# Normalized decay mixing with residual, plus a top-2 routed mixture of experts

A Trainium2 kernel in raw Bass, and a series of changes to it. Each change is traced through the code, then its result is given.

The kernel normalizes row tiles, multiplies them by a decay matrix on the tensor engine, adds the result into `xs` and stores it group by group, while a top-2 routing table is built. It then loops over super-blocks of up to five gathered row tiles of one expert and splits the hidden dimension into seven chunks. Per step the tensor engine computes up products into `ab`, ACT applies Silu, the vector engine multiplies the halves into `g`, and the transposed `g` passes through `gT_ps` into down products that accumulate in `out_ps`. Operands are split into high and low parts, and the `silu`, `g`, `gT` and `y` buffers reuse the bytes of `xs`. Every order between engines comes from counting semaphores such as `g_ready`, `ab_full` and `gT_ready`, some of which start with a credit.

## The inputs

The reference program's inputs, by name, type and shape:

~~~text
L0_attn_x: float32 [2, 1024, 512]
L0_attn_weight: float32 [2, 512]
L0_attn_bias: float32 [512]
L0_attn_decay_value: float32 [2, 1]
L0_ffn_gate_w: float32 [512, 8]
L0_ffn_w1: float32 [8, 512, 1792]
L0_ffn_w2: float32 [8, 1792, 512]
L0_ffn_w3: float32 [8, 512, 1792]
~~~

## The kernel

This version passes the check below. Parts that the changes do not touch are left out, as marked.

~~~python
from contextlib import ExitStack
import concourse.bass as bass
from concourse import mybir
F32 = mybir.dt.float32
F32R = mybir.dt.float32r
I32 = mybir.dt.int32
U32 = mybir.dt.uint32
ALU = mybir.AluOpType
ACT = mybir.ActivationFunctionType
AX_X = mybir.AxisListType.X
ds = bass.ds
P = 128
TOP_K = 2
EPS = 1e-5
TPS = 5
RAW_BUF = [0, 1, 2, 0, 1, 2, 1]
W13_BUF = [0, 1, 2, 0, 1, 2, 3]
W2_BUF = [0, 1, 2, 0, 1, 2, 3]
def reuse_distance(bufs):
    n = len(bufs)
    return [next(d for d in range(1, n + 1) if bufs[(c - d) % n] == bufs[c]) for c in range(n)]
def decay_moe_kernel(nc, x, weight, bias, decay_value, gate_w, w1, w2, w3, out):
    B, S, D = x.shape
    T = B * S
    E, _, M = w1.shape
    NT = T // P
    DC = D // P
    MC = M // len(RAW_BUF)
    NCH = M // MC
    MP = MC // P
    SLOTS = TPS * P
    NS = (TOP_K * T + E * (SLOTS - 1)) // SLOTS
    NST = NS + 1
    NTAB = NST * TPS
    G = 4
    NG = NT // G
    NKT = TOP_K * NT
    PICK = 8
    MAX_SB = -(-T // SLOTS)
    W13 = DC * 2 * MC
    W2E = MP * D
    RAW_DIST, W2_DIST = map(reuse_distance, (RAW_BUF, W2_BUF))
    def w2_used(k):
        q, r = divmod(k, NCH)
        return q * (NCH - 1) + r + 1 if r < NCH - 1 else (q + 1) * (NCH - 1) + 1
    RAW_CREDIT = 1 + max(RAW_DIST[n % NCH] - n - 1 for n in range(2, NCH + 2))
    USED_CREDIT = 1 + max(-w2_used(n - W2_DIST[n % NCH]) for n in range(1, NCH + 1))
    DECAY_CREDIT = 2
    XN_CREDIT = 16
    BASE_CREDIT = 4
    G_CREDIT = 2
    GT_CREDIT = 1
    Y_CREDIT = 1
# ... lines 54 to 56 left out
    xn_dram = nc.dram_tensor("xn_rows", (T + P, D), F32).ap()
    xn_tiles = xn_dram[0:T, :].rearrange("(t p) d -> t p d", p=P)
    ctx = ExitStack()
    with ctx:
        ctx.enter_context(nc.allow_non_contiguous_dma(reason="small vectors"))
        at = [nc.sbuf_base + (-nc.sbuf_base) % 64]
        def place(name, shape, dt, offset=None):
            size = 4
            for n in shape[1:]:
                size *= n
            if offset is None:
                offset = at[0]
                at[0] += size + (-size) % 64
            return nc.alloc_sbuf_tensor_at(name, shape, dt, offset=offset)
        raw_at, raw = [], []
        for b in range(3):
# ... lines 73 to 80 left out
        w2_hi, w2_lo = [], []
        for b in range(4):
            w2_at.append(at[0])
            w2_hi.append(place(f"w2_hi{b}", [P, W2E], F32R))
            w2_lo.append(place(f"w2_lo{b}", [P, W2E], F32R))
        o = w2_at[1]
        power = [place(f"power{k}", [P, D], F32, o + 4 * D * k) for k in range(2)]
        w1_row = place("w1_row", [P, D], F32, o + 8 * D)
        bias_row = place("bias_row", [P, D], F32, o + 12 * D)
        decay = place("decay", [P, DC, D], F32, o + 16 * D)
        zeros = place("zeros", [P, D], F32, o + (16 + 4 * DC) * D)
        diagonal = place("diagonal", [P, D], F32, o + (20 + 4 * DC) * D)
        ones_row = place("ones_row", [P, D], F32, o + (24 + 4 * DC) * D)
        assert (28 + 4 * DC) * D <= at[0] - o
        x_at = at[0]
        xs = place("xs", [P, NT, D], F32)
        o = x_at
        silu, g, gT_hi, gT_lo, y = [], [], [], [], []
        for j in range(2):
            silu.append(place(f"silu{j}", [P, MC], F32, o)); o += 4 * MC
        for j in range(TPS):
            g.append(place(f"g{j}", [P, MC], F32, o)); o += 4 * MC
        for j in range(TPS):
            gT_hi.append(place(f"gT_hi{j}", [P, MP, P], F32R, o)); o += 4 * MC
            gT_lo.append(place(f"gT_lo{j}", [P, MP, P], F32R, o)); o += 4 * MC
        assert o <= x_at + 4 * (NT - G) * D
        o = x_at + 4 * (NT - TPS) * D
        for j in range(TPS):
            y.append(place(f"y{j}", [P, D], F32, o)); o += 4 * D
        xg_at = at[0]
        xg = [place(f"x_rows{j}", [P, D], F32) for j in range(TPS)]
        xT_at = at[0]
        xT_hi = [place(f"xT_hi{j}", [P, DC, P], F32R) for j in range(TPS)]
        xT_lo = [place(f"xT_lo{j}", [P, DC, P], F32R) for j in range(TPS)]
        pick_tile = place("pick_tile", [P, NKT, 2, NTAB], F32, xT_at)
        logitsT = place("logitsT", [P, T], F32, xT_at)
        assert T <= TPS * 2 * D
        xn = [place(f"xn{q}", [P, D], F32, xg_at + 4 * D * q) for q in range(G)]
        assert G <= TPS and NKT * 2 * NTAB <= TPS * 2 * D
        xnT = place("xnT", [P, NT, DC, P], F32, w13_at[2])
        assert NT * D <= 4 * W13
# ... lines 122 to 135 left out
        w0_col = place("w0_col", [P, DC], F32)
        gate = place("gate", [P, DC, E], F32)
        stats = place("stats", [P, NT, 6], F32)
        mv = place("mv", [P, NT, 2], F32)
# ... lines 140 to 144 left out
        R = [place(f"route{n}", [P, NT, E], F32) for n in range(8)]
        V = [place(f"route_v{n}", [P, NT], F32) for n in range(8)]
        C = [place(f"count{n}", [P, E], F32) for n in range(8)]
        Q = [place(f"sb_tab{n}", [P, NST, E], F32) for n in range(3)]
# ... lines 149 to 163 left out
        def psum(name):
            return ctx.enter_context(nc.psum_tensor(name, [P, D], F32))
        ab = [psum(f"ab{b}") for b in range(2)]
        gT_ps = psum("gT_ps")
        out_ps = [psum(f"out_ps{j}") for j in range(TPS)]
        decay_ps = [gT_ps, out_ps[TPS - 1]]
        logitsT_ps = [out_ps[1], out_ps[2]]
        logits = out_ps[0][:, 0:NT * E]
# ... lines 172 to 174 left out
        def sem(name):
            return ctx.enter_context(nc.semaphore(name))
# ... lines 177 to 211 left out
        hi2_done = sem("hi2_done")
        lo13_done = sem("lo13_done")
        lo2_done = sem("lo2_done")
        chunk_used = sem("chunk_used")
        ids_copied = sem("ids_copied")
        gathered = [sem(f"gathered{j}") for j in range(TPS)]
        xT_full = sem("xT_full")
        xT_hi_done = sem("xT_hi_done")
        xT_ready = sem("xT_ready")
        ab_full = sem("ab_full")
        silu_ready = sem("silu_ready")
        g_ready = sem("g_ready")
        gT_full = sem("gT_full")
        gT_hi_done = sem("gT_hi_done")
        gT_ready = sem("gT_ready")
        out_full = sem("out_full")
        y_ready = sem("y_ready")
        y_added = sem("y_added")
        TURN_AT = [(0, 1)] + [(n,) for n in range(2, TPS)] + [()]
        NT_ROW, EXPERT_ROW = 0, 1
        def tiles_of(eng, s):
            return eng.value_load(tab[0:1, NT_ROW, ds(s, 1)], min_val=0, max_val=TPS)
        def expert_of(eng, s):
            return eng.value_load(tab[0:1, EXPERT_ROW, ds(s, 1)], min_val=0, max_val=E - 1)
        def for_tiles(eng, nt, body, between=None):
            for j in reversed(range(TPS)):
                if j:
                    with eng.If(nt > j):
                        body(j)
                else:
                    body(j)
                if between:
                    between(TPS - 1 - j)
        def bc(ap, shape):
            return ap.to_broadcast(shape)
        block = ctx.enter_context(nc.Block())
        @block.sync
        def _(sp):
            sp.dma_start(dv[:, :], decay_value.rearrange("k a -> a k").to_broadcast([P, 2])).then_inc(dv_loaded, 16)
            sp.dma_start(w1_row[:, :], weight[1:2, :].to_broadcast([P, D])).then_inc(w1_loaded, 16)
            for n in range(NG):
                sp.dma_start(xs[:, n * G:(n + 1) * G, :], x_tiles[n]).then_inc(x_loaded[n], 16)
                if n == 0:
                    sp.dma_start(w0_col[:, :], weight[0, :].rearrange("(k p) -> p k", p=P)).then_inc(w0_loaded, 16)
                    sp.dma_start(gate[:, :, :], gate_w.rearrange("(k p) e -> p k e", p=P)).then_inc(gate_loaded, 16)
                    sp.dma_start(bias_row[:, :], bias.rearrange("(a d) -> a d", a=1).to_broadcast([P, D]))\
                        .then_inc(bias_loaded, 16)
            with sp.Fori(0, NG) as i:
                for q in range(G):
                    sp.wait_ge(xn_ready, i * G + q + 1)
                    sp.dma_start(xn_tiles[ds(i * G + q, 1)].rearrange("a p d -> (a p) d"),
                                 xn[q][:, :]).then_inc(xn_stored[q], 16)
            sp.wait_ge(tab_ready, 1)
            def load_chunk(expert, c, buf):
                w13_dst = raw[buf][:, 0:W13].rearrange("p (k h m) -> p k h m", k=DC, h=2)
                for h, w in enumerate((w1, w3)):
                    src = w[ds(expert, 1), :, c * MC:(c + 1) * MC].rearrange("a (k p) m -> (a p) k m", p=P)
                    sp.dma_start(w13_dst[:, :, h, :], src).then_inc(raw_loaded[buf], 16)
                src = w2[ds(expert, 1), c * MC:(c + 1) * MC, :].rearrange("a (k p) d -> (a p) k d", p=P)
                sp.dma_start(raw[buf][:, W13:W13 + W2E].rearrange("p (k d) -> p k d", k=MP), src)\
                    .then_inc(raw_loaded[buf], 16)
# ... lines 273 to 287 left out
        def _(pool):
# ... lines 289 to 322 left out
            def base_group(i, *stored):
                for q in range(G):
                    pool.wait_ge(decay_out_ready, i * G + (q + 1 + DECAY_CREDIT))
                    xt = xs[:, ds(i * G + q, 1), :].rearrange("p a d -> p (a d)")
                    pool.tensor_tensor(xt, xt, decay_out[q][:, :], ALU.add).then_inc(base_ready, 1)
                pool.wait_ge(base_ready, i * G + (G + BASE_CREDIT))
                pool.dma_start(out_tiles[ds(i, 1)].rearrange("a p q d -> (a p) q d"),
                               xs[:, ds(i * G, G), :]).then_inc(*stored)
            with pool.Fori(0, NG - 1) as i:
                base_group(i, base_stored, 16)
            def lo2(c, s, n):
                pool.wait_ge(hi2_done, s * NCH + (n + 1))
                pool.tensor_tensor(w2_lo[W2_BUF[c]][:, :], raw[RAW_BUF[c]][:, W13:W13 + W2E],
                                   w2_hi[W2_BUF[c]][:, :].bitcast(F32), ALU.subtract).then_inc(lo2_done, 1)
            def gather(s):
                pool.tensor_copy(gather_ids[:, :], ids[:, ds(s * TPS, TPS)]).then_inc(ids_copied, 1)
                pool.reg_add(copies, copies, 1)
                for j in reversed(range(TPS)):
                    pool.wait_ge(spare_stored, 32)
                    pool.wait_ge(ids_copied, copies)
                    pool.indirect_dma_start(xg[j][:, :], None, xn_dram,
                                            bass.IndirectOffsetOnAxis(ap=gather_ids[:, j:j + 1], axis=0))\
                        .then_inc(gathered[j], 16)
# ... lines 346 to 356 left out
            with pool.Fori(0, NS) as s:
                nt = tiles_of(pool, s)
                with pool.If(nt > 0):
                    for n in range(1, NCH + 1):
# ... lines 361 to 364 left out
                        if n == 1:
                            with pool.If(s > 0):
                                pool.wait_ge(y_added, added)
                            pool.tensor_copy(scatter_ids[:, :], ids[:, ds(s * TPS, TPS)]).then_inc(ids_copied, 1)
                            pool.reg_add(copies, copies, 1)
                            pool.wait_ge(ids_copied, copies)
                    def add(j):
                        pool.reg_add(computed, computed, 1)
                        pool.reg_add(added, added, 16)
                        pool.wait_ge(spare_stored, 32)
                        pool.wait_ge(y_ready, computed)
                        pool.indirect_dma_start(out, bass.IndirectOffsetOnAxis(ap=scatter_ids[:, j:j + 1], axis=0),
                                                y[j][:, :], None, compute_op=ALU.add).then_inc(y_added, 16)
# ... lines 378 to 380 left out
        def _(act):
            act.wait_ge(consts_ready, 12)
            def turned_out(t, q):
                act.wait_ge(xnT_full, t + 1)
                act.activation(xnT[:, ds(t, 1), :, :].rearrange("p a k t -> p (a k t)"), ab[q % 2][:, :], ACT.Copy)\
                    .then_inc(xnT_ready, 1)
            def root(n):
                act.wait_ge(var_ready, n + 1)
                act.activation(sd[:, n * G:(n + 1) * G], mv[:, n * G:(n + 1) * G, 1], ACT.Sqrt,
                               bias=eps[:, 0:1]).then_inc(sd_ready, 1)
            act.activation(scrap[:, 7:8], eps[:, 0:1], ACT.Sqrt)
            root(0)
            for n in range(NG):
                for q in range(G):
                    turned_out(n * G + q, q)
                if n + 1 < NG:
                    root(n + 1)
                else:
                    act.wait_ge(base_ready, 1)
                    act.activation(scrap[:, 6:7], scrap[:, 5:6], ACT.Exp)
                act.wait_ge(logitsT_full, n + 1)
                act.activation(logitsT[0:E, n * G * P:(n + 1) * G * P], logitsT_ps[n % 2][0:E, :], ACT.Copy)\
                    .then_inc(logitsT_ready, 1)
            act.wait_ge(shifted_ready, 1)
            act.activation(R[1][:, :, :], R[0][:, :, :], ACT.Exp).then_inc(exp_ready, 1)
            act.wait_ge(y_ready, Y_CREDIT)
            act.activation(scrap[:, 4:5], scrap[:, 3:4], ACT.Silu)
            def decayed_out(i, q):
                act.wait_ge(decay_full, i * G + q + 1)
                act.wait_ge(base_ready, i * G + (q + 1 - G + BASE_CREDIT))
                act.activation(decay_out[q][:, :], decay_ps[q % 2][:, :], ACT.Copy).then_inc(decay_out_ready, 1)
            with act.Fori(0, NG - 1) as i:
                for q in range(G):
                    decayed_out(i, q)
            def hi13(s, n, h):
                c = n % NCH
                b = RAW_BUF[c]
                loads = sum(RAW_BUF[m % NCH] == b for m in range(n + 1))
                act.wait_ge(raw_loaded[b], s * (48 * RAW_BUF.count(b)) + 48 * loads)
                part = slice(h * W13 // 2, (h + 1) * W13 // 2)
                act.activation(w13_hi[W13_BUF[c]][:, part], raw[b][:, part], ACT.Copy).then_inc(hi13_done, 1)
            def hi2(s, n):
                c = n % NCH
                if n:
                    act.wait_ge(chunk_used, s * (NCH - 1) + (w2_used(n - W2_DIST[c]) + USED_CREDIT))
                act.activation(w2_hi[W2_BUF[c]][:, :], raw[RAW_BUF[c]][:, W13:W13 + W2E], ACT.Copy)\
                    .then_inc(hi2_done, 1)
            def turn_hi(s, n):
                j = TPS - 1 - n
                act.wait_ge(xT_full, s * TPS + (n + 1))
                act.activation(xT_hi[j][:, :, :].rearrange("p k t -> p (k t)"), ab[j % 2][:, :], ACT.Copy)\
                    .then_inc(xT_hi_done, 1)
            for h in range(2):
                hi13(0, 0, h)
            hi2(0, 0)
            act.wait_ge(table_full, 1)
            for h in range(2):
                hi13(0, 1, h)
            for q in range(G):
                decayed_out(NG - 1, q)
            for n in range(TPS):
                turn_hi(0, n)
            act.wait_ge(base_stored, 16 * (NG - 1))
            units = act.alloc_register("act_units")
            turned = act.alloc_register("act_turned")
            tiles = act.alloc_register("act_tiles")
            for r in (units, turned, tiles):
                act.reg_mov(r, 0)
            with act.Fori(0, NS) as s:
                nt = tiles_of(act, s)
                with act.If(nt > 0):
                    for step in range(NCH + 1):
                        def unit(j):
                            if step > 0:
                                act.reg_add(turned, turned, 1)
                                act.wait_ge(gT_full, turned)
                                act.activation(gT_hi[j][:, :, :].rearrange("p k t -> p (k t)"),
                                               gT_ps[:, 0:MC], ACT.Copy).then_inc(gT_hi_done, 1)
                            if step < NCH:
                                act.reg_add(units, units, 1)
                                act.wait_ge(ab_full, units)
                                act.activation(silu[j % 2][:, :], ab[j % 2][:, 0:MC], ACT.Silu)\
                                    .then_inc(silu_ready, 1)
                        def split(place):
                            if step == NCH:
                                for n in TURN_AT[place]:
                                    turn_hi(s + 1, n)
                            elif place == TPS - 1:
                                for h in range(2):
                                    hi13(s, step + 2, h)
                                hi2(s, step + 1)
                        for_tiles(act, nt, unit, split)
                    def result(j):
                        act.reg_add(tiles, tiles, 1)
                        act.wait_ge(out_full, tiles)
                        act.wait_ge(last_base_stored, 16)
                        act.wait_ge(ids_copied, s * 2 + 2)
                        act.activation(y[j][:, :], out_ps[j][:, :], ACT.Copy,
                                       scale=slot_w[:, ds(s * TPS + j, 1)]).then_inc(y_ready, 1)
                    for_tiles(act, nt, result)
        @block.vector
        def _(dve):
            steps = [0]
            def step_of(ins):
                steps[0] += 1
                ins.then_inc(dve_step, 1)
                return steps[0]
            def chain(ins):
                dve.wait_ge(dve_step, step_of(ins))
            dve.memset(scrap[:, 8:9], 0.0).then_inc(decay_out_ready, DECAY_CREDIT)
            dve.memset(scrap[:, 9:10], 0.0).then_inc(lo13_done, RAW_CREDIT)
            dve.memset(scrap[:, 10:11], 0.0).then_inc(g_ready, G_CREDIT)
            dve.memset(scrap[:, 11:12], 0.0).then_inc(gT_ready, GT_CREDIT)
            for q in range(G):
# ... lines 495 to 498 left out
            for k in range(2):
                last = dve.tensor_tensor_scan(power[k][:, :], bc(dv[:, k:k + 1], [P, D]), diagonal[:, :], 0.0,
                                              ALU.mult, ALU.add)
            chain(last)
            dve.wait_ge(w1_loaded, 16)
            for k in range(DC):
                n = D - k * P
                last = dve.tensor_tensor(decay[:, k, 0:n], power[1][:, 0:n], w1_row[:, k * P:D], ALU.mult)
            chain(last)
            def variances(n):
                dve.wait_ge(x_loaded[n], 16)
                tiles = range(n * G, (n + 1) * G)
                done = [step_of(dve.bn_stats(stats[:, t, :], xs[:, t, :])) for t in tiles]
                for t, count in zip(tiles, done):
                    dve.wait_ge(dve_step, count)
                    last = dve.bn_aggr(mv[:, t, :], stats[:, t, :])
                last.then_inc(var_ready, 1)
            def normalize(n):
                part = slice(n * G, (n + 1) * G)
                dve.wait_ge(var_ready, n + 1)
                dve.wait_ge(sd_ready, n + 1)
                chain(dve.reciprocal(rs[:, part], sd[:, part]))
                chain(dve.scalar_tensor_tensor(nt1[:, part], mv[:, part, 1], EPS, rs[:, part], ALU.add, ALU.mult))
                chain(dve.scalar_tensor_tensor(nt1[:, part], nt1[:, part], -0.5, rs[:, part], ALU.mult, ALU.mult))
                chain(dve.scalar_tensor_tensor(rstd[:, part], nt1[:, part], 1.5, rs[:, part], ALU.add, ALU.mult))
                for q in range(G):
                    t = n * G + q
# ... lines 526 to 541 left out
            def over_e(v):
                return bc(v[:, :].unsqueeze(2), te)
            def by_e(v):
                return bc(v[:, :].unsqueeze(1), te)
            dve.wait_ge(logits_full, NG)
            lg = logits.rearrange("p (t e) -> p t e", e=E)
# ... lines 548 to 615 left out
            for k, hot in enumerate((4, 6)):
                last = step_of(dve.tensor_tensor(R[3 + 2 * k][:, :, :], R[hot][:, :, :], rank[:, :, :], ALU.mult))
            dve.wait_ge(dve_step, last)
            for k in range(TOP_K):
                last = step_of(dve.tensor_reduce(slot_f[:, k, :], R[3 + 2 * k][:, :, :], AX_X, ALU.add))
            dve.wait_ge(dve_step, last)
            chain(dve.tensor_copy(slot_i[:, :, :], slot_f[:, :, :]))
            lanes = P - 1
# ... lines 624 to 628 left out
            for k in range(TOP_K):
                for t in range(0, NT, PICK):
                    part, kt = slice(t, t + PICK), slice(k * NT + t, k * NT + t + PICK)
                    lane_shape, tile_shape = [P, PICK, P], [P, PICK, NTAB]
                    def along(v):
                        return bc(v.unsqueeze(2), tile_shape)
                    chain(dve.tensor_tensor(pick_tile[:, kt, 0, :], bc(lane_iota[:, 0:NTAB].unsqueeze(1), tile_shape),
                                            along(tile_f[:, k, part]), ALU.is_equal))
                    chain(dve.tensor_tensor(pick_tile[:, kt, 1, :], pick_tile[:, kt, 0, :],
                                            along(top_w[:, k, part]), ALU.mult))
                    dve.tensor_tensor(pick_tile[:, kt, 0, :], pick_tile[:, kt, 0, :],
                                      along(token1[:, part]), ALU.mult)
                    dve.tensor_tensor(pick_lane[:, kt, :], bc(lane_iota[:, :].unsqueeze(1), lane_shape),
                                      bc(lane_f[:, k, part].unsqueeze(2), lane_shape),
                                      ALU.is_equal).then_inc(pick_ready, 1)
            def lo13(c, s, n, h):
                part = slice(h * W13 // 2, (h + 1) * W13 // 2)
                dve.wait_ge(hi13_done, s * (2 * NCH) + (2 * n + h + 1))
                ins = dve.tensor_tensor(w13_lo[W13_BUF[c]][:, part], raw[RAW_BUF[c]][:, part],
                                        w13_hi[W13_BUF[c]][:, part].bitcast(F32), ALU.subtract)
                if h == 1:
                    ins.then_inc(lo13_done, 1)
# ... lines 651 to 657 left out
            for n in range(2):
                for h in range(2):
                    lo13(n, 0, n, h)
            def turn_lo(s, n):
                j = TPS - 1 - n
                dve.wait_ge(xT_hi_done, s * TPS + (n + 1))
                dve.tensor_tensor(xT_lo[j][:, :, :].rearrange("p k t -> p (k t)"), ab[j % 2][:, :],
                                  xT_hi[j][:, :, :].rearrange("p k t -> p (k t)").bitcast(F32),
                                  ALU.subtract).then_inc(xT_ready, 1)
            for n in range(TPS):
                turn_lo(0, n)
            units = dve.alloc_register("dve_units")
            turned = dve.alloc_register("dve_turned")
            dve.reg_mov(units, 0)
            dve.reg_mov(turned, 0)
            with dve.Fori(0, NS) as s:
                nt = tiles_of(dve, s)
                with dve.If(nt > 0):
                    for step in range(NCH + 1):
                        def unit(j):
                            if step > 0:
                                dve.reg_add(turned, turned, 1)
                                dve.wait_ge(gT_hi_done, turned)
                                dve.tensor_tensor(gT_lo[j][:, :, :].rearrange("p k t -> p (k t)"),
                                                  gT_ps[:, 0:MC],
                                                  gT_hi[j][:, :, :].rearrange("p k t -> p (k t)").bitcast(F32),
                                                  ALU.subtract).then_inc(gT_ready, 1)
                            if step < NCH:
                                dve.reg_add(units, units, 1)
                                dve.wait_ge(silu_ready, units)
                                dve.tensor_tensor(g[j][:, :], ab[j % 2][:, MC:2 * MC], silu[j % 2][:, :],
                                                  ALU.mult).then_inc(g_ready, 1)
                        def split(place):
                            n = step + 2
                            if step == NCH:
                                for n in TURN_AT[place]:
                                    turn_lo(s + 1, n)
                            elif place == TPS - 1:
                                for h in range(2):
                                    lo13(n % NCH, s, n, h)
                        for_tiles(dve, nt, unit, split)
        @block.tensor
        def _(pe):
            def turn(dst, src, *done):
                for k in range(DC):
                    last = pe.transpose(dst[:, k * P:(k + 1) * P], src[:, k * P:(k + 1) * P], ident[:, :])
                last.then_inc(*done)
            pe.wait_ge(consts_ready, 12)
            pe.wait_ge(gate_loaded, 16)
            def turn_xn(t):
                pe.wait_ge(xn_ready, t + 1)
                if t >= 2:
                    pe.wait_ge(xnT_ready, t - 1)
                turn(ab[t % 2], xn[t % G], xnT_full, 1)
            def turn_logits(n):
                pe.wait_ge(logitsT_ready, n + 1)
                for t in range(n * G, (n + 1) * G):
                    last = pe.transpose(logits[:, t * E:(t + 1) * E], logitsT[0:E, t * P:(t + 1) * P],
                                        ident[0:E, 0:E])
                last.then_inc(logits_full, 1)
            for n in range(NG):
                for t in range(n * G, (n + 1) * G):
# ... lines 720 to 723 left out
                for k in range(DC):
                    last = pe.matmul(logitsT_ps[n % 2][0:E, :].rearrange("e (q t) -> e q t", q=G), gate[:, k, :],
                                     xnT[:, n * G:(n + 1) * G, k, :], start=(k == 0), stop=(k == DC - 1))
                last.then_inc(logitsT_full, 1)
            turn_logits(NG - 1)
            pe.wait_ge(decay_ready, DC)
            def decay_product(t):
                pe.wait_ge(decay_out_ready, t - 1 + DECAY_CREDIT)
                for k in range(DC):
                    last = pe.matmul(decay_ps[t % 2][:, k * P:D], xnT[:, t, k, :], decay[:, k, 0:D - k * P],
                                     start=(k == 0), stop=(k == DC - 1), skip_group_check=True)
                last.then_inc(decay_full, 1)
            PREFIX_AT, TABLE_AT = 3, NT - G
            for t in range(PREFIX_AT):
# ... lines 738 to 744 left out
            for kt in range(NKT):
                pe.wait_ge(pick_ready, kt // PICK + 1)
                last = pe.matmul(table_ps, pick_lane[:, kt, :],
                                 pick_tile[:, kt, :, :].rearrange("p a n -> p (a n)"),
                                 start=(kt == 0), stop=(kt == NKT - 1))
            last.then_inc(table_full, 1)
            for t in range(TABLE_AT, NT):
                decay_product(t)
            def turn_rows(s, n):
                j = TPS - 1 - n
                pe.wait_ge(gathered[j], s * 16 + 16)
                if n >= 2:
                    pe.wait_ge(xT_ready, s * TPS + (n - 1))
                turn(ab[j % 2], xg[j], xT_full, 1)
            for n in range(TPS):
                turn_rows(0, n)
            before_last = pe.alloc_register("before_last")
            all_g = pe.alloc_register("all_g")
            all_gT = pe.alloc_register("all_gT")
            this_gT = pe.alloc_register("this_gT")
            tiles = pe.alloc_register("tiles")
            for r, start in ((before_last, G_CREDIT - 1), (all_g, G_CREDIT), (all_gT, GT_CREDIT),
                             (this_gT, GT_CREDIT + 1), (tiles, Y_CREDIT)):
                pe.reg_mov(r, start)
            def turn_g(j):
                pe.wait_ge(gT_ready, all_gT)
                for k in range(MP):
                    last = pe.transpose(gT_ps[:, k * P:(k + 1) * P], g[j][:, k * P:(k + 1) * P], ident[:, :])
                last.then_inc(gT_full, 1)
                pe.reg_add(all_gT, all_gT, 1)
            def up(c, j):
                w_hi, w_lo = w13_hi[W13_BUF[c]], w13_lo[W13_BUF[c]]
                pe.wait_ge(g_ready, before_last)
                n = 0
                for k in range(DC):
                    part = slice(k * 2 * MC, (k + 1) * 2 * MC)
                    for lhs, rhs in ((xT_hi, w_hi), (xT_hi, w_lo), (xT_lo, w_hi)):
                        last = pe.matmul(ab[j % 2][:, :], lhs[j][:, k, :], rhs[:, part],
                                         start=(n == 0), stop=(n == 3 * DC - 1))
                        n += 1
                last.then_inc(ab_full, 1)
                pe.reg_add(before_last, before_last, 1)
                pe.reg_add(all_g, all_g, 1)
            def down(c, j):
                v_hi, v_lo = w2_hi[W2_BUF[c]], w2_lo[W2_BUF[c]]
                pe.wait_ge(gT_ready, this_gT)
                pe.reg_add(this_gT, this_gT, 1)
                n = 0
                for k in range(MP):
                    part = slice(k * D, (k + 1) * D)
                    for lhs, rhs in ((gT_hi, v_hi), (gT_hi, v_lo), (gT_lo, v_hi)):
                        last = pe.matmul(out_ps[j][:, :], lhs[j][:, k, :], rhs[:, part],
                                         start=(c == 0 and n == 0),
                                         stop=(c == NCH - 1 and n == 3 * MP - 1))
                        n += 1
                if c == NCH - 1:
                    last.then_inc(out_full, 1)
                    pe.reg_add(tiles, tiles, 1)
                elif j == 0:
                    last.then_inc(chunk_used, 1)
            with pe.Fori(0, NS) as s:
                nt = tiles_of(pe, s)
                with pe.If(nt > 0):
                    for step in range(NCH):
                        pe.wait_ge(g_ready, all_g)
                        pe.wait_ge(lo13_done, s * NCH + (step + 1 + RAW_CREDIT))
                        if step == 0:
                            pe.wait_ge(xT_ready, s * TPS + TPS)
                        def unit(j):
                            if step > 0:
                                turn_g(j)
                            up(step, j)
                        for_tiles(pe, nt, unit)
                        if step > 0:
                            pe.wait_ge(lo2_done, s * NCH + (step + RAW_CREDIT))
                            if step == 1:
                                pe.wait_ge(y_ready, tiles)
                            for_tiles(pe, nt, lambda j: down(step - 1, j))
                    pe.wait_ge(g_ready, all_g)
                    pe.wait_ge(lo2_done, s * NCH + (NCH + RAW_CREDIT))
                    def finish(place):
                        if place:
                            tile = TPS - place
                            with pe.If(nt > tile):
                                down(NCH - 1, tile)
                        for n in TURN_AT[place]:
                            turn_rows(s + 1, n)
                    for_tiles(pe, nt, turn_g, finish)
                    down(NCH - 1, 0)
_INS = ['L0_attn_x', 'L0_attn_weight', 'L0_attn_bias', 'L0_attn_decay_value', 'L0_ffn_gate_w',
        'L0_ffn_w1', 'L0_ffn_w2', 'L0_ffn_w3']
def kernel(**inputs):
    import numpy as _np
    import concourse.bacc as _bacc
    from concourse import mybir as _mybir
    from concourse.bass_utils import run_bass_kernel_spmd as _run
    nc = _bacc.Bacc("TRN2", target_bir_lowering=False, num_devices=1)
    arrays, args = {}, []
    for name in _INS:
        a = _np.ascontiguousarray(inputs[name])
        arrays[f"in_{name}_dram"] = a
        args.append(nc.dram_tensor(f"in_{name}_dram", a.shape, _mybir.dt.from_np(a.dtype), kind="ExternalInput").ap())
    B, S, D = inputs['L0_attn_x'].shape
    out = nc.dram_tensor("out_0_dram", (B * S + 128, D), _mybir.dt.from_np(_np.dtype('float32')),
                         kind="ExternalOutput").ap()
    decay_moe_kernel(nc, *args, out)
    r = _run(nc, [arrays], core_ids=[0])
    return r.results[0]["out_0_dram"][:B * S].reshape(B, S, D)
~~~

## The check

Each version is built for the chip and then run in the instruction-level simulator with its race detector on. The run must end, and the outputs must be finite and agree with the reference within bounds. A version can fail by a data race (a PSUM bank conflict among them), a semaphore race, a deadlock, NaN or inf, wrong values, a read of memory that it has not written, or a refusal by the build. The simulator fills memory that was never written with NaN and refuses most reads of bytes that still belong to an earlier tile.

## Change 1, to the kernel above

~~~diff
--- before.py
+++ after.py
@@ -96,7 +96,7 @@
         xs = place("xs", [P, NT, D], F32)
         o = x_at
         silu, g, gT_hi, gT_lo, y = [], [], [], [], []
-        for j in range(2):
+        for j in range(3):
             silu.append(place(f"silu{j}", [P, MC], F32, o)); o += 4 * MC
         for j in range(TPS):
             g.append(place(f"g{j}", [P, MC], F32, o)); o += 4 * MC
~~~

The change allocates a third `silu` buffer, which moves `g`, `gT_hi` and `gT_lo` up by `4 * MC` bytes within the `xs` region. Two things are to be checked: whether the shifted buffers still end below `y[0]` and the rows of the last base group, and whether every `xs` row under their new addresses has been stored, as counted by `base_stored`, before its first overwrite.

`up` puts `2 * MC` columns into a `[P, D]` bank, so D is `2 * MC`. The list is now 3 `silu`, 5 `g` and 10 `gT` buffers of `4 * MC` bytes, 36 × D in all instead of 34 × D. Eight `psum` tensors in eight banks of 512 words keep DC at 4 or less, so `assert NT * D <= 4 * W13` caps NT at 16. The assert on `o` already needed 34 <= 4 * (NT - 4), which in whole groups of four leaves NT = 16. `y[0]` begins at 44 × D and the last group, tiles 12 to 15, at 48 × D. The buffers end 8 × D bytes below `y[0]`.

One `xs` tile is `4 * D` bytes, so 36 × D spans tiles 0 to 8. `base_group` for i = 0, 1, 2 stores tiles 0 to 11 and adds 16 each time. `act.wait_ge(base_stored, 16 * (NG - 1))` asks for 48 ahead of ACT's loop, which writes `silu` and `gT_hi`. DVE writes `g` after `silu_ready` and `gT_lo` after `gT_hi_done`. Every overwrite follows all three stores.

Verdict: it passes the check.

Result: the version passed the check.

## Change 2, on top of change 1

~~~diff
--- before.py
+++ after.py
@@ -227,7 +227,6 @@
         out_full = sem("out_full")
         y_ready = sem("y_ready")
         y_added = sem("y_added")
-        TURN_AT = [(0, 1)] + [(n,) for n in range(2, TPS)] + [()]
         NT_ROW, EXPERT_ROW = 0, 1
         def tiles_of(eng, s):
             return eng.value_load(tab[0:1, NT_ROW, ds(s, 1)], min_val=0, max_val=TPS)
@@ -242,6 +241,10 @@
                     body(j)
                 if between:
                     between(TPS - 1 - j)
+        def up_bank(step, j):
+            return gT_ps if step == 0 and j == 0 else ab[j % 2]
+        def silu_of(step, j):
+            return silu[2 if step == 0 and j == 0 else j % 2]
         def bc(ap, shape):
             return ap.to_broadcast(shape)
         block = ctx.enter_context(nc.Block())
@@ -450,21 +453,26 @@
                 nt = tiles_of(act, s)
                 with act.If(nt > 0):
                     for step in range(NCH + 1):
+                        def gate(j):
+                            act.reg_add(units, units, 1)
+                            act.wait_ge(ab_full, units)
+                            act.activation(silu_of(step, j)[:, :], up_bank(step, j)[:, 0:MC], ACT.Silu)\
+                                .then_inc(silu_ready, 1)
+                        def split_g(j):
+                            act.reg_add(turned, turned, 1)
+                            act.wait_ge(gT_full, turned)
+                            act.activation(gT_hi[j][:, :, :].rearrange("p k t -> p (k t)"),
+                                           gT_ps[:, 0:MC], ACT.Copy).then_inc(gT_hi_done, 1)
                         def unit(j):
+                            if step == 1:
+                                gate(j)
                             if step > 0:
-                                act.reg_add(turned, turned, 1)
-                                act.wait_ge(gT_full, turned)
-                                act.activation(gT_hi[j][:, :, :].rearrange("p k t -> p (k t)"),
-                                               gT_ps[:, 0:MC], ACT.Copy).then_inc(gT_hi_done, 1)
-                            if step < NCH:
-                                act.reg_add(units, units, 1)
-                                act.wait_ge(ab_full, units)
-                                act.activation(silu[j % 2][:, :], ab[j % 2][:, 0:MC], ACT.Silu)\
-                                    .then_inc(silu_ready, 1)
+                                split_g(j)
+                            if step != 1 and step < NCH:
+                                gate(j)
                         def split(place):
                             if step == NCH:
-                                for n in TURN_AT[place]:
-                                    turn_hi(s + 1, n)
+                                turn_hi(s + 1, place)
                             elif place == TPS - 1:
                                 for h in range(2):
                                     hi13(s, step + 2, h)
@@ -685,13 +693,13 @@
                             if step < NCH:
                                 dve.reg_add(units, units, 1)
                                 dve.wait_ge(silu_ready, units)
-                                dve.tensor_tensor(g[j][:, :], ab[j % 2][:, MC:2 * MC], silu[j % 2][:, :],
+                                dve.tensor_tensor(g[j][:, :], up_bank(step, j)[:, MC:2 * MC],
+                                                  silu_of(step, j)[:, :],
                                                   ALU.mult).then_inc(g_ready, 1)
                         def split(place):
                             n = step + 2
                             if step == NCH:
-                                for n in TURN_AT[place]:
-                                    turn_lo(s + 1, n)
+                                turn_lo(s + 1, place)
                             elif place == TPS - 1:
                                 for h in range(2):
                                     lo13(n % NCH, s, n, h)
@@ -779,7 +787,7 @@
                 for k in range(DC):
                     part = slice(k * 2 * MC, (k + 1) * 2 * MC)
                     for lhs, rhs in ((xT_hi, w_hi), (xT_hi, w_lo), (xT_lo, w_hi)):
-                        last = pe.matmul(ab[j % 2][:, :], lhs[j][:, k, :], rhs[:, part],
+                        last = pe.matmul(up_bank(c, j)[:, :], lhs[j][:, k, :], rhs[:, part],
                                          start=(n == 0), stop=(n == 3 * DC - 1))
                         n += 1
                 last.then_inc(ab_full, 1)
@@ -811,9 +819,12 @@
                         if step == 0:
                             pe.wait_ge(xT_ready, s * TPS + TPS)
                         def unit(j):
-                            if step > 0:
+                            if step > 1:
                                 turn_g(j)
                             up(step, j)
+                            if step == 1:
+                                pe.wait_ge(g_ready, before_last)
+                                turn_g(j)
                         for_tiles(pe, nt, unit)
                         if step > 0:
                             pe.wait_ge(lo2_done, s * NCH + (step + RAW_CREDIT))
@@ -823,12 +834,11 @@
                     pe.wait_ge(g_ready, all_g)
                     pe.wait_ge(lo2_done, s * NCH + (NCH + RAW_CREDIT))
                     def finish(place):
+                        turn_rows(s + 1, place)
                         if place:
                             tile = TPS - place
                             with pe.If(nt > tile):
                                 down(NCH - 1, tile)
-                        for n in TURN_AT[place]:
-                            turn_rows(s + 1, n)
                     for_tiles(pe, nt, turn_g, finish)
                     down(NCH - 1, 0)
 _INS = ['L0_attn_x', 'L0_attn_weight', 'L0_attn_bias', 'L0_attn_decay_value', 'L0_ffn_gate_w',
~~~

The change moves each super-block's step-0, tile-0 up product to `gT_ps` and `silu[2]`, runs `turn_g` after `up` in step 1, and turns one row tile per place. Two things are to be checked: whether `gT_ps` is fully read before each switch between up product and transpose, and whether the tensor, ACT and vector engines process gates, splits and turns in compatible orders.

Each super-block closes with `down(NCH - 1, 0)`, which waits `gT_ready` on `this_gT`: one credit plus every subtract so far, its own tile's included. ACT and DVE have then read all transposes before the next step 0 writes `gT_ps`. In the first super-block the bank was `decay_ps[0]`. ACT reads it in `decayed_out(NG - 1, 2)`, ahead of `turn_hi(0, n)` on a queue that the Trainium skill (PSUM — Partial Sum Buffer) calls strict FIFO, and step 0 waits `xT_ready` for all five turns. In the other direction, step 1 opens with `pe.wait_ge(g_ready, all_g)`, two credits plus every multiply, so the product in `gT_ps` is read before `turn_g`.

In step 1 the tensor engine runs `up` then `turn_g`, ACT runs `gate` then `split_g`, and DVE subtracts and multiplies after both signals. The added `before_last` wait needs nothing later than the previous unit's multiply, whose product and, inside step 1, transpose are already issued. Later steps transpose first on all engines. At step 7, place p handles tile 4 - p and then turn p on all three, and from n = 2 on `turn_rows` waits for turn n - 2. No wait points at later work.

Verdict: it passes the check.

Result: the version passed the check.

## Change 3, on top of change 2

~~~diff
--- before.py
+++ after.py
@@ -814,7 +814,8 @@
                 nt = tiles_of(pe, s)
                 with pe.If(nt > 0):
                     for step in range(NCH):
-                        pe.wait_ge(g_ready, all_g)
+                        if step != 1:
+                            pe.wait_ge(g_ready, all_g)
                         pe.wait_ge(lo13_done, s * NCH + (step + 1 + RAW_CREDIT))
                         if step == 0:
                             pe.wait_ge(xT_ready, s * TPS + TPS)
~~~

The change skips the tensor engine's `g_ready` wait on `all_g` at the start of step 1. Two things are to be checked: whether the `before_last` wait in `up` protects the `ab` bank and `silu` buffer that the first step-1 unit reuses, and whether `g[j]` is complete and `gT_ps` fully read before the first step-1 `turn_g`.

Let k up products precede the first one of step 1. `before_last` starts at 1 and rises once per `up`, so this `up` waits for `g_ready` at k + 1; with two credits that means k - 1 multiplies. `for_tiles` ends every step with `body(0)`, so the one multiply not covered belongs to step 0, tile 0, which reads `gT_ps` and `silu[2]`. Every earlier unit, the users of `ab[j % 2]` and `silu[j % 2]`, is finished. ACT's read is included, because the multiply waits `silu_ready`. The reused bank is free, and ACT rewrites the reused `silu` buffer only after `ab_full` of this product.

Inside `up`, `before_last` rises to k + 2. `pe.wait_ge(g_ready, before_last)` stands between `up` and `turn_g`, and k + 2 less two credits is k multiplies, all of step 0's among them. `g[nt - 1]` is complete, even for nt = 1, and the product in `gT_ps` has been read. Older transposes are covered by `pe.wait_ge(gT_ready, all_gT)`, one credit plus one count per earlier `turn_g`. The waits at steps 0 and 2 to 6 still stand.

Verdict: it passes the check.

Result: the version passed the check.

## Change 4, on top of change 2

~~~diff
--- before.py
+++ after.py
@@ -787,7 +787,7 @@
                 for k in range(DC):
                     part = slice(k * 2 * MC, (k + 1) * 2 * MC)
                     for lhs, rhs in ((xT_hi, w_hi), (xT_hi, w_lo), (xT_lo, w_hi)):
-                        last = pe.matmul(up_bank(c, j)[:, :], lhs[j][:, k, :], rhs[:, part],
+                        last = pe.matmul(ab[j % 2][:, :], lhs[j][:, k, :], rhs[:, part],
                                          start=(n == 0), stop=(n == 3 * DC - 1))
                         n += 1
                 last.then_inc(ab_full, 1)
@@ -814,7 +814,8 @@
                 nt = tiles_of(pe, s)
                 with pe.If(nt > 0):
                     for step in range(NCH):
-                        pe.wait_ge(g_ready, all_g)
+                        if step != 1:
+                            pe.wait_ge(g_ready, all_g)
                         pe.wait_ge(lo13_done, s * NCH + (step + 1 + RAW_CREDIT))
                         if step == 0:
                             pe.wait_ge(xT_ready, s * TPS + TPS)
~~~

The change makes `up` write `ab[j % 2]` for every step and tile, and drops the `all_g` wait before step 1. Two things are to be checked: whether the first step-1 `up` finds its `ab` bank already read under the `before_last` wait, and whether the bank `up` fills at step 0, tile 0 is the one `gate` and the vector multiply read.

`up` for step 0, tile 0 now fills `ab[0]`, and with nt odd the first `up` of step 1 fills `ab[0]` next. After k products its `before_last` is k + 1, two of which are credits, so k - 1 multiplies are done and only tile 0's is open. That multiply and its `gate` address `up_bank(0, 0)`, which is `gT_ps`. The last unit that read `ab[0]` lies at least two products back, so the bank has no pending reader and this place holds.

At step 0, tile 0 the product goes to `ab[0]` and raises `ab_full`. ACT's `gate` then reads `gT_ps[:, 0:MC]` and DVE reads `gT_ps[:, MC:2 * MC]`, where `up` wrote nothing. In the first super-block both halves hold a finite decay product, since `decay_ps[0]` is `gT_ps`. In later ones the lower half holds `g[0]` of the last chunk, transposed. `g[0]` of chunk 0 is thus Silu of stale data times stale data, while the real product is overwritten unread. `turn_g(0)` and `down(0, 0)` carry it into `out_ps[0]` and the output. All semaphore counts still match, so the run ends with wrong rows.

Verdict: it gives wrong values.

Result: the version gave wrong values.

~~~text
output 0 (2, 1024, 512): relative error 1.240e-01 (under 2e-2 is asked for); farthest at (0, 255, 40): 6.410170078277588 for -4.90205717086792
~~~

## Change 5, on top of change 2

~~~diff
--- before.py
+++ after.py
@@ -456,7 +456,7 @@
                         def gate(j):
                             act.reg_add(units, units, 1)
                             act.wait_ge(ab_full, units)
-                            act.activation(silu_of(step, j)[:, :], up_bank(step, j)[:, 0:MC], ACT.Silu)\
+                            act.activation(silu[j % 2][:, :], up_bank(step, j)[:, 0:MC], ACT.Silu)\
                                 .then_inc(silu_ready, 1)
                         def split_g(j):
                             act.reg_add(turned, turned, 1)
@@ -814,7 +814,8 @@
                 nt = tiles_of(pe, s)
                 with pe.If(nt > 0):
                     for step in range(NCH):
-                        pe.wait_ge(g_ready, all_g)
+                        if step != 1:
+                            pe.wait_ge(g_ready, all_g)
                         pe.wait_ge(lo13_done, s * NCH + (step + 1 + RAW_CREDIT))
                         if step == 0:
                             pe.wait_ge(xT_ready, s * TPS + TPS)
~~~

The change has `gate` write `silu[j % 2]` at every step and drops the tensor engine's `all_g` wait before step 1. Two things are to be checked: whether the buffer `gate` fills at step 0, tile 0 is the one the vector multiply reads through `silu_of`, and whether `before_last` alone protects the bank that the first step-1 `up` overwrites.

At step 0, tile 0 `gate` now writes `silu[j % 2]`, which is `silu[0]`, and raises `silu_ready`. The vector multiply of that unit waits for this count and then reads `silu_of(step, j)`, which is `silu[2]`. `gate` holds the kernel's write of `silu`, and its index is now only 0 or 1. `silu[2]` lies 2 × `4 * MC` bytes above `x_at`. Since D is `2 * MC`, that is `4 * D`, the first half of `xs` tile 1. Those bytes were last written as `xs`, by the in-place add in `base_group`. The multiply therefore reads bytes that still belong to `xs`, and the simulator refuses the read. A chip would take residual sums for gate values and compute a wrong `g[0]`.

At the other place the first step-1 `up` waits for all multiplies but tile 0's. That unit's product sits in `gT_ps`, so the `ab` bank being overwritten has no reader left. The dropped wait does no harm there, and the refused read comes earlier, at step 0 of the first super-block that has tiles.

Verdict: it reads memory that it has not written, or goes out of bounds.

Result: the version read memory that it had not written, or went out of bounds.

~~~text
RuntimeError: Attempt to read data for sbuf tensor silu2_79 (id: 36) accessed memory that's potentially conflicting with
  - xs_76 (line 70, 
~~~

## Change 6, on top of change 2

~~~diff
--- before.py
+++ after.py
@@ -693,8 +693,7 @@
                             if step < NCH:
                                 dve.reg_add(units, units, 1)
                                 dve.wait_ge(silu_ready, units)
-                                dve.tensor_tensor(g[j][:, :], up_bank(step, j)[:, MC:2 * MC],
-                                                  silu_of(step, j)[:, :],
+                                dve.tensor_tensor(g[j][:, :], up_bank(step, j)[:, MC:2 * MC], silu[j % 2][:, :],
                                                   ALU.mult).then_inc(g_ready, 1)
                         def split(place):
                             n = step + 2
@@ -814,7 +813,8 @@
                 nt = tiles_of(pe, s)
                 with pe.If(nt > 0):
                     for step in range(NCH):
-                        pe.wait_ge(g_ready, all_g)
+                        if step != 1:
+                            pe.wait_ge(g_ready, all_g)
                         pe.wait_ge(lo13_done, s * NCH + (step + 1 + RAW_CREDIT))
                         if step == 0:
                             pe.wait_ge(xT_ready, s * TPS + TPS)
~~~

The change makes the vector multiply read `silu[j % 2]` at every step and drops the tensor engine's `all_g` wait before step 1. Two things are to be checked: whether the first step-1 `up` writes an `ab` bank whose readers are covered by `before_last`, and whether the `silu` buffer multiplied at step 0, tile 0 holds the result that `gate` wrote for that unit.

Take a full super-block, nt = 5. Step 0 puts tiles 4, 3, 2, 1 into `ab[0]`, `ab[1]`, `ab[0]`, `ab[1]` and tile 0 into `gT_ps`. After k products `before_last` is k + 1, two of them credits, so the first step-1 `up` starts with all multiplies done except tile 0's. It writes `ab[0]`, last read for tile 2, so the bank is safe.

At step 0, tile 0 `gate` writes `silu_of(0, 0)`, which is `silu[2]`, but DVE multiplies by `silu[j % 2]`, which is `silu[0]`. That buffer holds tile 2's result, so `g[0]` is wrong. The read is also unordered against ACT. In step 1 `gate(4)` writes `silu[0]` as soon as `ab_full` reports `up(1, 4)`, and that product needed only four of the five multiplies. The fifth is the one reading `silu[0]`. With no `all_g` wait, no count makes ACT's write follow it, so ACT can overwrite `silu[0]` under DVE's read. The race detector meets this write during the run, while values are compared only after the run ends.

Verdict: it fails with a data race.

Result: the version failed with a data race.

~~~text
RaceCondition: Single-core race (core 0)
WRITE(silu0_77) without proper synchronization with prior op READ(silu0_77) which is DVE instruction #186, but this WRITE is only synchronized with DVE instructions through #185.
Prior Instruction I-1833 : DVE TensorTensor wait:S[silu_ready]>=R[DVE_dve_units] out=[dt.float32@g0_80_set:[[256, 128], [1, 256]]] in=[dt.float32@gT_ps_set+256:[[512, 128], [1, 256]], dt.float32@silu0_77_set:[[256, 128], [1, 256]]] op=AluOpType.mult  update:S[g_ready]++1
Current Instruction I-960 : ACT Activation wait:S[ab_full]>=R[Activation_act_units] out=[dt.float32@silu0_77_set:[[256, 128], [1, 256]]] in=[dt.float32@ab0_set:[[512, 128], [1, 256]], 0, 1, 0] func=ActivationFunctionType.Silu  update:S[silu_ready]++1
~~~
